# A change to a kernel

A Trainium2 kernel in raw Bass. Each change is traced through the code before it is run; then its result is given, and at the end why.

## The inputs

The reference program's inputs, by name, type and shape:

~~~text
x: float32 [3125, 256]
src: int32 [50000]
dst: int32 [50000]
edge_attr_64: float32 [50000, 64]
edge_weight: float32 [50000]
L0_gnn_W: float32 [512, 256]
L0_gnn_b: float32 [256]
L0_mix_wq: float32 [256, 256]
L0_mix_wk: float32 [256, 256]
L0_mix_wv: float32 [256, 256]
L0_mix_wo: float32 [256, 256]
L0_mix_bo: float32 [256]
L0_mix_ln_k_g: float32 [64]
L0_mix_ln_k_b: float32 [64]
L0_mix_ln_v_g: float32 [64]
L0_mix_ln_v_b: float32 [64]
L0_ffn_router_w: float32 [32, 256]
L0_ffn_router_b: float32 [32]
L0_ffn_W1: float32 [32, 256, 64]
L0_ffn_b1: float32 [32, 64]
L0_ffn_W2: float32 [32, 64, 256]
L0_ffn_b2: float32 [32, 256]
L1_gnn_W1: float32 [256, 256]
L1_gnn_b1: float32 [256]
L1_gnn_W2: float32 [256, 256]
L1_gnn_b2: float32 [256]
L1_gnn_W3: float32 [256, 256]
L1_gnn_b3: float32 [256]
L1_mix_t: float32 [4]
L1_mix_w_qkv: float32 [256, 384]
L1_mix_mem_kv: float32 [2, 4, 32, 4]
L1_mix_w_out: float32 [128, 256]
L1_mix_b_out: float32 [256]
L1_mix_g_out: float32 [256]
L1_mix_g_pre: float32 [256]
L1_ffn_attention_mask: float32 [8, 1, 1, 128]
L1_ffn_wr: float32 [256, 1]
L1_ffn_br: float32 [1]
L1_ffn_w1: float32 [256, 1024]
L1_ffn_b1: float32 [1024]
L1_ffn_w2: float32 [1024, 256]
L1_ffn_b2: float32 [256]
L2_gnn_eps: float32 []
L2_gnn_ee_w1: float32 [64, 256]
L2_gnn_ee_b1: float32 [256]
L2_gnn_ee_w2: float32 [256, 256]
L2_gnn_ee_b2: float32 [256]
L2_gnn_w1: float32 [256, 1024]
L2_gnn_b1: float32 [1024]
L2_gnn_g1: float32 [1024]
L2_gnn_be1: float32 [1024]
L2_gnn_w2: float32 [1024, 1024]
L2_gnn_b2: float32 [1024]
L2_gnn_g2: float32 [1024]
L2_gnn_be2: float32 [1024]
L2_gnn_w3: float32 [1024, 256]
L2_gnn_b3: float32 [256]
L2_gnn_bn_g: float32 [256]
L2_gnn_bn_b: float32 [256]
L2_mix_wq: float32 [256, 256]
L2_mix_bq: float32 [256]
L2_mix_wk: float32 [256, 256]
L2_mix_bk: float32 [256]
L2_mix_wv: float32 [256, 256]
L2_mix_bv: float32 [256]
L2_mix_wo: float32 [256, 256]
L2_mix_bo: float32 [256]
L2_ffn_sW1: float32 [256, 256]
L2_ffn_sb1: float32 [256]
L2_ffn_sW2: float32 [256, 128]
L2_ffn_sb2: float32 [128]
L2_ffn_sW3: float32 [128, 256]
L2_ffn_sb3: float32 [256]
L2_ffn_eW1: float32 [4, 256, 128]
L2_ffn_eb1: float32 [4, 128]
L2_ffn_eW2: float32 [4, 128, 64]
L2_ffn_eb2: float32 [4, 64]
L2_ffn_eW3: float32 [4, 64, 256]
L2_ffn_eb3: float32 [4, 256]
L2_ffn_gW: float32 [256, 4]
L2_ffn_gb: float32 [4]
L3_gnn_W_l: float32 [256, 256]
L3_gnn_b_l: float32 [256]
L3_gnn_W_r: float32 [256, 256]
L3_gnn_gamma: float32 [256]
L3_gnn_beta: float32 [256]
L3_mix_Wq: float32 [256, 256]
L3_mix_Wkv: float32 [512, 256]
L3_mix_Wproj: float32 [256, 256]
L3_mix_bproj: float32 [256]
L3_ffn_gate_w: float32 [256, 16]
L3_ffn_gate_b: float32 [16]
L3_ffn_w1: float32 [16, 256, 512]
L3_ffn_b1: float32 [16, 512]
L3_ffn_w2: float32 [16, 512, 256]
L3_ffn_b2: float32 [16, 256]
L3_ffn_gamma: float32 [256]
L3_ffn_beta: float32 [256]
~~~

## The kernel

This version passes the check below. Parts that the changes do not touch are left out, as marked.

~~~python
from contextlib import ExitStack
import numpy as np
import concourse.bass as bass
from concourse import mybir
F32, BF16, I32, I16 = mybir.dt.float32, mybir.dt.bfloat16, mybir.dt.int32, mybir.dt.int16
ALU = mybir.AluOpType
ACT = mybir.ActivationFunctionType
AX = mybir.AxisListType.X
NODES, D = 3125, 256
T, R = 25, 125
EDGES, CH = 50000, 128
BLK = 8
# ... lines 13 to 21 left out
TABLES = 4
FIVE = 5
EDIM = 64
# ... lines 25 to 44 left out
    def sb(self, name, shape, dt=F32):
        return self.stack.enter_context(self.nc.sbuf_tensor(f"{self.name}_{name}", shape, dt))
    def ps(self, name, shape, dt=F32):
        return self.stack.enter_context(self.nc.psum_tensor(f"{self.name}_{name}", shape, dt))
    def sem(self, name):
        self.sems.append(self.nc.alloc_semaphore(f"{self.name}_{name}"))
        return self.sems[-1]
    def block(self):
        return self.stack.enter_context(self.nc.Block())
def tiles(eng, body):
    with eng.Fori(0, T // 2) as i:
        body(2 * i, 0)
        body(2 * i + 1, 1)
    body(T - 1, 0)
# ... lines 59 to 92 left out
        last = k["A"][:].rearrange("p t n -> p (t n)").bitcast(I32)[:, 0:NB]
# ... lines 94 to 97 left out
        own = s.sb("own", [CH, 1])
# ... lines 99 to 101 left out
        most, before, coef = s.sb("most", [R, 1]), s.sb("before", [R, 2]), s.sb("coef", [R, 2, 7])
# ... lines 103 to 112 left out
        got = [spare[0:R, n * 3 * CH:(n + 1) * 3 * CH].bitcast(I32) for n in range(9)]
# ... lines 114 to 125 left out
        block = s.block()
# ... lines 127 to 230 left out
                dve.tensor_scalar(since[:, n, :], at["steps"], before[:, n:n + 1], None, ALU.is_ge)
                dve.tensor_scalar(tile_since[:, n, :], at["steps"][0:T, :], tile_before[:, n:n + 1], None, ALU.is_ge)
            dve.drain()
            for n in range(2):
                dve.tensor_tensor(since[:, 2 + n, :], since[:, n, :], at["steps"], ALU.mult)
                dve.tensor_tensor(tile_since[:, 2 + n, :], tile_since[:, n, :], at["steps"][0:T, :], ALU.mult)
# ... lines 237 to 294 left out
            pe.matmul(small[0:T, 3:4], at["tile_size"], first[:, 0:1], start=True, stop=True)
# ... lines 296 to 320 left out
def edges_and_counts(nc, d, k):
    LOTS = ((0, 6), (6, 6), (12, 5))
    SETS = ((0, 4, 2), (4, 4, 4), (8, 4, 7), (12, 4, 9), (16, 3, 12), (19, 3, 14), (22, 3, 16))
    NL, NS, RING, ROWS, STORED = len(LOTS), len(SETS), 6, 8, 5
# ... lines 325 to 332 left out
        w1 = s.sb("w1", [EDIM + 1, D])
# ... lines 334 to 339 left out
        earlier = s.sb("earlier", [CH, 6, CH])
# ... lines 341 to 346 left out
        S = [s.sb(f"S{b}", [CH, D])[:] for b in range(3)] + [flat_qkv[:, n * D:(n + 1) * D] for n in range(3)] + [k["fold"][:, n, :] for n in range(2)]
# ... lines 348 to 356 left out
            s.sem, ("loaded", "setup", "row_free", "lot_ready", "to_ready", "set_ready",
                    "P_ready", "P_kept", "hid_ready", "hid_kept", "S_ready", "S_kept", "sum_ready", "sum_kept", "ct_ready",
                    "ct_kept"))
# ... lines 360 to 362 left out
        block = s.block()
# ... lines 364 to 368 left out
            def fetch(at, l, q):
                a, n = LOTS[l][0] + 2 * q, min(2, LOTS[l][1] - 2 * q)
                to = slice(2 * q * CH, (2 * q + n) * CH)
                sp.dma_start(src_row[l][:, to], d["src_row"][:, bass.ds(at + a * CH, n * CH)].broadcast_to((CH, n * CH))
                             ).then_inc(row_in[l], 16)
                sp.dma_start(attr[l][:, to], d["attr"][:, bass.ds(at + a * CH, n * CH)]).then_inc(attr_in[l], 16)
# ... lines 375 to 549 left out
def rest_of_edges(nc, d, k):
    with Stage(nc, "rest") as s:
        iota_r, iota_h = s.sb("iota_r", [CH, R]), s.sb("iota_h", [CH, R], BF16)
        ahead_of, own = s.sb("ahead_of", [CH, CH]), s.sb("own", [CH, 1])
        tile_neg = s.sb("tile_neg", [128, T])
        w1 = s.sb("w1", [EDIM + 1, D])
# ... lines 556 to 561 left out
        to_dst, same, earlier = s.sb("to_dst", [CH, R]), s.sb("same", [CH, CH]), s.sb("earlier", [CH, CH])
        found, moved = s.sb("found", [CH, 1]), s.sb("moved", [CH, 1])
        row, row_q, row_i = s.sb("row", [CH, 1]), s.sb("row_q", [CH, 1]), s.sb("row_i", [CH, 1], I32)
        scatter_to = s.sb("scatter_to", [CH, 1], I32)
        place, onehot = s.sb("place", [CH, 10, R], BF16), s.sb("onehot", [CH, 10, R], BF16)
        P, S, hidden, hid_sum = s.sb("P", [R, CH]), s.sb("S", [CH, D]), s.sb("hidden", [CH, D + 1]), s.sb("hid_sum", [R, D])
# ... lines 568 to 574 left out
            s.sem, ("loaded", "setup", "fetched", "made", "P_ready", "P_kept", "hid_kept", "S_ready", "S_kept", "sum_ready",
                    "added", "to_ready", "hots", "ct_ready", "ct_kept", "landed", "stored", "started", "done"))
        block = s.block()
# ... lines 578 to 595 left out
                sp.dma_start(hid_sum[:].unsqueeze(1), k["hid_dram"][:, bass.ds(tile, 1), :]).then_inc(fetched, 16)
# ... lines 597 to 608 left out
                sp.dma_start(k["hid_dram"][:, bass.ds(tile, 1), :], hid_sum[:].unsqueeze(1)).then_inc(stored, 16)
# ... lines 610 to 631 left out
        def _(dve):
# ... lines 633 to 637 left out
            def body(i):
# ... lines 639 to 694 left out
                dve.drain().then_inc(hots, 1)
# ... lines 696 to 710 left out
        def _(act):
            act.wait_ge(setup, 1)
            def body(i):
                act.wait_ge(P_ready, 2 * i + 2)
                settle(act, started)
                act.activation(P[:], P_ps[:, 0:CH], ACT.Copy).then_inc(P_kept, 1)
# ... lines 717 to 719 left out
                act.activation(S[:], S_ps[:, 0:D], ACT.Copy).then_inc(S_kept, 1)
            every(act, body)
        @block.tensor
        def _(pe):
            pe.wait_ge(loaded, 112)
            pe.wait_ge(setup, 1)
            def body(i):
# ... lines 727 to 731 left out
                pe.matmul(hid_ps[:, 0:D], attr[:], w1[:], start=True, stop=True).then_inc(P_ready, 1)
                pe.wait_ge(P_kept, i + 1)
                settle(pe, started)
                pe.matmul(S_ps[:, 0:D], P[:], k["xn"][:, bass.ds(tile, 1), :].rearrange("p a n -> p (a n)"), start=True,
                          stop=True).then_inc(S_ready, 1)
# ... lines 737 to 739 left out
                pe.wait_ge(hots, i + 1)
                settle(pe, started)
                for l in range(5):
                    to = ct_ps[:, l * R:(l + 1) * R] if l < 4 else ct_ps4[:, 0:R]
                    for x in range(2):
                        counted = pe.matmul(to, place[:, 2 * l + x, :], onehot[:, 2 * l + x, :], start=(x == 0), stop=(x == 1),
# ... lines 746 to 759 stand in the diff
    first_in = outer.sem("first_in")
    with Stage(nc, "early") as s:
        block = s.block()
        @block.sync
        def _(sp):
            for b in range(FIVE):
                sp.dma_start(first[b], k["ct_dram"][b]).then_inc(first_in, 16)
    return first, first_in
def aggregate(nc, d, k, name, x3, first, first_in, source, factor=None, gcn=None):
    times = 3 if gcn else 1
    A, x, wide = k["A"], k["x"], D + 2
    with Stage(nc, name) as s:
# ... lines 772 to 775 left out
        based, one, rest_one, two, parts, over = map(s.sem, ("based", "one", "rest_one", "two", "parts", "over"))
# ... lines 777 to 779 left out
        if gcn:
            tail = k["xnT"][:].rearrange("p c n -> p (c n)")[:, 3 * T * CH // 2:]
            w3, mid = (tail[:, n * 2 * D:(n + 1) * 2 * D].rearrange("p (c n) -> p c n", c=2) for n in range(2))
# ... lines 783 to 785 left out
            b3, u1, u2 = (k["gates"][:, n * D:(n + 1) * D] for n in range(3))
# ... lines 787 to 790 left out
        block = s.block()
# ... lines 792 to 940 left out
    A, x, RING = k["A"], k["x"], 3
    with Stage(nc, name) as s:
        xt = [s.sb(f"xt{b}", [128, 2, R]) for b in range(RING)]
        pt = [s.ps(f"pt{b}", [128, 2, 256]) for b in range(RING)]
        out = [s.ps(f"out{b}", [R, 512]) for b in range(RING)]
        scaled, turned, xt_ready, out_ready, out_free = map(s.sem, ("scaled", "turned", "xt_ready", "out_ready", "out_free"))
        block = s.block()
        @block.scalar
        def _(act):
            for t in range(T):
                act.wait_ge(turned, t + 1)
                if t >= RING:
                    act.wait_ge(out_ready, t - RING + 1)
                act.activation(xt[t % RING][:], pt[t % RING][:, :, 0:R], ACT.Copy).then_inc(xt_ready, 1)
        @block.tensor
        def _(pe):
            def turn(t):
                pe.wait_ge(scaled, t + 1)
                if t >= RING:
                    pe.wait_ge(xt_ready, t - RING + 1)
                for c in range(2):
                    last = pe.transpose(pt[t % RING][:, c, 0:R], A[:, t, c * 128:(c + 1) * 128], k["ident"][0:R, 0:R])
                last.then_inc(turned, 1)
# ... lines 964 to 992 left out
        block = s.block()
# ... lines 994 to 1022 left out
        def _(act):
            act.wait_ge(var_ready, 1)
            act.activation(root[:], rv[:], ACT.Sqrt).then_inc(root_ready, 1)
def norm_turn(nc, d, k, name, source, rows_to, rms=False, x_in=None, xn_free=None):
    LOT = 5
# ... lines 1028 to 1034 left out
        pt = [s.ps(f"pt{b}", [128, 2, 256]) for b in range(4)]
        var_ready, root_ready, scaled, rows_ready, xr_ready, turned, pt_free = map(
            s.sem, ("var_ready", "root_ready", "scaled", "rows_ready", "xr_ready", "turned", "pt_free"))
        block = s.block()
# ... lines 1039 to 1069 left out
            def columns(i):
                for t in range(i * LOT, (i + 1) * LOT):
                    dve.wait_ge(turned, t + 1)
                    dve.tensor_copy(k["xnT"][:, :, t * R:(t + 1) * R], pt[t % 4][:, :, 0:R]).then_inc(pt_free, 1)
# ... lines 1074 to 1110 left out
def ln_sums(nc, d, k, name, wkv, heads):
    hd, G, LOT, RING = D // heads, 2 * heads, 3, 6
    lots = [(a, min(LOT, T - a)) for a in range(0, T, LOT)]
    FEW = 5
# ... lines 1115 to 1123 left out
        row, scaled = s.sb("row", [1, 2 * D]), s.sb("scaled", [128, 2, 128])
# ... lines 1125 to 1127 left out
         ranked) = map(s.sem, ("loaded", "setup", "centred", "kv_ready", "squared", "reduced", "var_ready", "root_ready", "z_ready",
                               "added", "summed", "done", "row_ready", "ranked"))
# ... lines 1130 to 1132 left out
        block = s.block()
# ... lines 1134 to 1265 left out
        bias = s.sb("bias", [R, 2 * D])
# ... lines 1267 to 1276 left out
        loaded, setup, kv_ready, kv_free, z_ready, z_free, part, root_ready, done = map(
            s.sem, ("loaded", "setup", "kv_ready", "kv_free", "z_ready", "z_free",
                    "part", "root_ready", "done"))
        block = s.block()
        @block.sync
        def _(sp):
            sp.dma_start(w[:], wkv).then_inc(loaded, 16)
            sp.dma_start(bias[:], bkv if bkv is not None else d["zero_row"]).then_inc(loaded, 16)
            sp.dma_start(gn[:], gain if gain is not None else d["zero_row"]).then_inc(loaded, 16)
            sp.dma_start(sh[:], shift if shift is not None else d["zero_row"]).then_inc(loaded, 16)
            sp.dma_start(mask[:], d["mask64"] if hd == 64 else d["mask32"]).then_inc(loaded, 16)
            sp.wait_ge(loaded, 80)
# ... lines 1289 to 1384 left out
        loaded, one, two, kept = map(s.sem, ("loaded", "one", "two", "kept"))
        block = s.block()
        dest = m1 if wq is not None else k["fold"]
        @block.sync
        def _(sp):
            sp.dma_start(woT[:], wo).then_inc(loaded, 16)
            sp.dma_start(wqs[:], wq if wq is not None else wo).then_inc(loaded, 16)
            sp.wait_ge(loaded, 32)
# ... lines 1393 to 1414 left out
def two_sources(nc, d, k, name, weight, bias, rows, finish, factors=None, zeroes=False):
# ... lines 1416 to 1418 left out
        xt = [s.sb(f"xt{b}", [128, 2, R]) for b in range(RING)]
        tmp = [s.sb(f"tmp{b}", [R, D]) for b in range(RING)]
        pt = [s.ps(f"pt{b}", [128, 2, 256]) for b in range(RING)]
        out = [s.ps(f"out{b}", [R, 512]) for b in range(RING)]
        loaded, scaled, turned, xt_ready, out_ready, out_free = map(
            s.sem, ("loaded", "scaled", "turned", "xt_ready", "out_ready", "out_free"))
        block = s.block()
# ... lines 1426 to 1459 left out
        def _(act):
            for t in range(T):
                act.wait_ge(turned, t + 1)
                if t >= RING:
                    act.wait_ge(out_ready, t - RING + 1)
                act.activation(xt[t % RING][:], pt[t % RING][:, :, 0:R], ACT.Copy).then_inc(xt_ready, 1)
# ... lines 1466 to 1484 left out
def linear_rows(nc, d, k, name, source, weight, nk, prepare, finish, n_out=D, vectors=(), temps=()):
    with Stage(nc, name) as s:
        w = s.sb("w", [128, nk, n_out])
        vec = [s.sb(f"vec{n}", [R, v[1]]) for n, v in enumerate(vectors)]
        tmp = [s.sb(f"tmp{n}", shape) for n, shape in enumerate(temps)]
        xs = [s.sb(f"xs{b}", [R, nk * 128]) for b in range(2)]
        xt = [s.sb(f"xt{b}", [128, nk, R]) for b in range(2)]
        pt = [s.ps(f"pt{b}", [128, 4, 128]) for b in range(2)]
        out = [s.ps(f"out{b}", [R, 512]) for b in range(2)]
        loaded, xs_ready, turned, xt_ready, out_ready, out_free = map(
            s.sem, ("loaded", "xs_ready", "turned", "xt_ready", "out_ready", "out_free"))
        block = s.block()
# ... lines 1497 to 1499 left out
        def _(sp):
            if in_dram:
                sp.dma_start(w[:], weight).then_inc(loaded, 16)
            for v, t in zip(vectors, vec):
                sp.dma_start(t[:], v[0]).then_inc(loaded, 16)
            sp.wait_ge(loaded, total)
        wt = w if in_dram else weight
        @block.scalar
        def _(act):
            act.wait_ge(loaded, total)
            def body(t, b):
                act.wait_ge(turned, t + 3)
                act.wait_ge(out_ready, t + 1)
                act.activation(xt[b][:], pt[b][:, 0:nk, 0:R], ACT.Copy).then_inc(xt_ready, 1)
            tiles(act, body)
        @block.tensor
        def _(pe):
# ... lines 1517 to 1519 left out
            def turn(t, b):
                pe.wait_ge(xs_ready, t + 1)
                pe.wait_ge(xt_ready, t + 1)
                for c in range(nk):
                    last = pe.transpose(pt[b][:, c, 0:R], xs[b][:, c * 128:(c + 1) * 128], k["ident"][0:R, 0:R])
                last.then_inc(turned, 1)
            def body(t, b):
                pe.wait_ge(xt_ready, t + 3)
                pe.wait_ge(out_free, t + 1)
                for c in range(nk):
                    last = pe.matmul(out[b][:, 0:n_out], xt[b][:, c, :], wt[:, c, :], start=(c == 0), stop=(c == nk - 1))
                last.then_inc(out_ready, 1)
            pe.sem_inc(xt_ready, 2)
            ahead(turn, body, False)(pe)
        @block.vector
        def _(dve):
            dve.wait_ge(loaded, total)
            dve.sem_inc(out_free, 2)
            def before(t, b):
                dve.wait_ge(turned, t + 1)
                prepare(dve, t, xs[b], vec, tmp)
                dve.drain().then_inc(xs_ready, 1)
            def body(t, b):
                dve.wait_ge(out_ready, t + 3)
                finish(dve, t, out[b][:, 0:n_out].rearrange("p (a n) -> p a n", a=1), vec, tmp)
                dve.drain().then_inc(out_free, 1)
            ahead(before, body, True)(dve)
def copy_in(source):
# ... lines 1548 to 1573 stand in the diff
        w = s.sb("w", [128, 2, n_out])
        bc = s.sb("bc", [R, n_out])
        out = [s.ps(f"out{b}", [R, 512]) for b in range(RING)]
        loaded, out_ready, out_free = map(s.sem, ("loaded", "out_ready", "out_free"))
        block = s.block()
        total = 16 * (1 + (bias is not None))
        @block.sync
        def _(sp):
            sp.dma_start(w[:], weight).then_inc(loaded, 16)
            if bias is not None:
                sp.dma_start(bc[:], bias).then_inc(loaded, 16)
            sp.wait_ge(loaded, total)
# ... lines 1586 to 1626 left out
        loaded, to_exp, exped = s.sem("loaded"), s.sem("to_exp"), s.sem("exped")
        block = s.block()
        soft = kind == "soft_two"
        @block.sync
        def _(sp):
            sp.dma_start(down[:].rearrange("p a n -> p (a n)"), d["down"][:, 32 - E:32]).then_inc(loaded, 16)
            sp.wait_ge(loaded, 16)
# ... lines 1634 to 1649 left out
            dve.tensor_copy(k["hots"][0][:, 0:T * E].rearrange("p (t e) -> p t e", e=E), one[:])
# ... lines 1651 to 1655 left out
            dve.tensor_copy(k["hots"][1][:, 0:T * E].rearrange("p (t e) -> p t e", e=E), two[:])
# ... lines 1657 to 1683 left out
def rank_gate(nc, d, k, name, keep):
    SHIFTS = (25, 18, 11, 4, 0)
# ... lines 1686 to 1879 left out
        def _(sp):
            sp.dma_start(above[:], d["above"]).then_inc(loaded, 16)
            sp.dma_start(numbers[:], d["numbers"]).then_inc(loaded, 16)
# ... lines 1883 to 1947 left out
def unsort_rows(nc, d, k, name, into, combine):
    LOT = 5
# ... lines 1950 to 1953 left out
        def _(pool):
            for t in range(T):
                for slot, to in enumerate(into):
                    pool.indirect_dma_start(to[:, t, :], None, k["result_dram"],
                                            bass.IndirectOffsetOnAxis(ap=k["pos"][:, t, slot:slot + 1], axis=0)
                                            ).then_inc(got[t // LOT], 16)
        @block.vector
        def _(dve):
            for i in range(T // LOT):
                dve.wait_ge(got[i], 16 * LOT * len(into))
                for t in range(i * LOT, (i + 1) * LOT):
                    combine(dve, t)
# ... lines 1966 to 2022 left out
            def turn(g):
                pe.wait_ge(x_in, 16 * g + 16)
                for c in range(2):
                    last = pe.transpose(pt[:, c, 0:128], xr[:, c * 128:(c + 1) * 128], k["ident"][:])
                last.then_inc(turned, 1)
# ... lines 2028 to 2125 left out
            def turn(g):
                pe.wait_ge(x_in[g % XB], 16 * (g // XB) + 16)
                if g >= 2:
                    pe.wait_ge(xT_ready, g - 1)
                for c in range(2):
                    last = pe.transpose(pt[g % 2][:, c, :], xr[g % XB][:, c * 128:(c + 1) * 128], k["ident"][:])
                last.then_inc(turned, 1)
# ... lines 2133 to 2204 left out
def softmax_keys(nc, d, k, name):
    C = 128
    with Stage(nc, name) as s:
# ... lines 2208 to 2230 left out
        def _(sp):
            for to, src in ((w, d["w_qkv"]), (g_pre, d["g_pre"]), (w_out, d["w_out"]), (mask, d["mask32"]),
                            (mem_k, d["mem_k"]), (mem_v, d["mem_v"])):
                sp.dma_start(to[:], src).then_inc(loaded, 16)
            sp.wait_ge(loaded, 96)
        @block.gpsimd
        def _(pool):
            def fetch(t, b):
                pool.wait_ge(kv_ready, t + 1)
                pool.tensor_copy(xt[b][:], k["xnT"][:, :, rows(t)]).then_inc(xt_ready, 1)
            tiles(pool, fetch)
# ... lines 2242 to 2262 left out
            def body(t, b):
                dve.wait_ge(kv_ready, t + 3)
                dve.wait_ge(used, t + 1)
                dve.tensor_copy(ks[b][:], kv_ps[b][0:R, 0:C])
                dve.tensor_copy(vs[b][:], kv_ps[b][0:R, C:2 * C])
                dve.drain().then_inc(kept, 1)
# ... lines 2269 to 2276 left out
        def _(act):
            act.wait_ge(low_ready, 1)
            act.activation(mem_e[:], mem_k[:], ACT.Exp, bias=low[:]).then_inc(mem_ready, 1)
            def body(t, b):
                act.wait_ge(kv_ready, t + 1)
                settle(act, started)
                act.activation(ke[b][:], keys[:, rows(t)], ACT.Exp, bias=low[:]).then_inc(ke_ready, 1)
            tiles(act, body)
        @block.tensor
        def _(pe):
# ... lines 2287 to 2297 left out
            pe.transpose(kv_ps[0][0:4, 0:C], mem_e[:], k["ident"][:]).then_inc(mem_turned, 1)
# ... lines 2299 to 2301 left out
            def make(t, b):
                pe.wait_ge(ke_ready, t + 1)
                pe.wait_ge(xt_ready, t + 1)
# ... lines 2305 to 2309 left out
            def add(t, b):
                pe.wait_ge(kept, t + 1)
                pe.matmul(acc[:, 0:C], vs[b][:], ks[b][:], start=False, stop=False, skip_group_check=True)
                pe.matmul(acc_sum[:, 0:1], ks[b][:], ones[:], start=False, stop=False,
                          skip_group_check=True).then_inc(used, 1)
# ... lines 2315 to 2318 left out
def batch(nc, name, sb_shapes, dve_steps, act_steps):
    with Stage(nc, name) as s:
        ts = [s.sb(f"t{n}", shape) for n, shape in enumerate(sb_shapes)]
        to_act, to_dve = s.sem("to_act"), s.sem("to_dve")
        block = s.block()
        @block.vector
        def _(dve):
            dve_steps(dve, ts, to_act, to_dve)
        @block.scalar
        def _(act):
            act_steps(act, ts, to_act, to_dve)
def mlp_ln(nc, d, k):
    H = 1024
    with Stage(nc, "mlp") as s:
        w2 = s.sb("w2", [128, 8, H])
# ... lines 2334 to 2343 stand in the diff
        stats, mv = s.sb("stats", [R, 2, 6]), s.sb("mv", [R, 2])
# ... lines 2345 to 2376 stand in the diff
                pe.wait_ge(zn_ready[layer], t + 1)
                for c in range(8):
                    last = pe.transpose(t_ps[:, c, 0:R], zn[layer][:, c * 128:(c + 1) * 128], k["ident"][0:R, 0:R])
# ... lines 2380 to 2412 stand in the diff
                act.wait_ge(inv_ready[layer], t + 1)
                act.activation(zn[layer][:], z[layer], ACT.Identity, bias=shift[layer][:],
                               scale=inv[layer][:]).then_inc(zn_ready[layer], 1)
            def relu(t, layer):
                g, be = ((g1, be1), (g2, be2))[layer]
                for c in range(8):
                    if c % 4 == 0:
# ... lines 2420 to 2441 stand in the diff
                    dve.wait_ge(h_ready[layer], 2 * t + (o + 1))
                    dve.tensor_tensor(z[layer][:, o * 512:(o + 1) * 512], h_ps[layer][:, o, :],
                                      bias[:, o * 512:(o + 1) * 512], ALU.add)
# ... lines 2445 to 2452 left out
                dve.drain()
                dve.scalar_tensor_tensor(shift[layer][:], mv[:, 0:1], -1.0, inv[layer][:], ALU.mult, ALU.mult)
# ... lines 2455 to 2473 stand in the diff
        ew1, ew2, ew3 = s.sb("ew1", [128, 4, 2, 128]), s.sb("ew2", [128, 4, 64]), s.sb("ew3", [65, 4, D])
        sb1, sb2 = s.sb("sb1", [128, 2]), s.sb("sb2", [128, 1])
# ... lines 2476 to 2479 left out
        sb3 = s.sb("sb3", [R, D])
        a_ps = [s.ps(f"a_ps{b}", [128, 512]) for b in range(2)]
        b_ps = s.ps("b_ps", [128, 512])
        o_ps = s.ps("o_ps", [R, 3, 512])
# ... lines 2484 to 2487 left out
        def _(sp):
            for to, name in ((sw1, "s_w1"), (sw2, "s_w2"), (sw3, "s_w3"), (ew1, "e_w1"), (ew2, "e_w2"), (ew3, "e_w3"),
                             (sb1, "s_b1"), (sb2, "s_b2"), (eb1, "e_b1"), (eb2, "e_b2"), (sb3, "sb3")):
                sp.dma_start(to[:], d[name]).then_inc(loaded, 16)
            sp.wait_ge(loaded, 176)
# ... lines 2493 to 2528 left out
        def _(act):
            act.wait_ge(loaded, 176)
            def group(t, g, n, p):
                for net in range(5):
                    m = 5 * n + net
                    act.wait_ge(one_ready, m + 1)
                    for o in range(2 if net == 0 else 1):
                        act.activation(h1[:, o, 0:g * R], a_ps[o][:, 0:g * R], ACT.Relu,
                                       bias=sb1[:, o:o + 1] if net == 0 else eb1[:, net - 1:net])
                    act.drain().then_inc(one_kept, 1)
                    act.wait_ge(two_ready, m + 1)
                    if net == 0:
                        act.activation(h2[:, 0:g * R], b_ps[:, 0:g * R], ACT.Relu, bias=sb2[:]).then_inc(two_kept, 1)
                    else:
                        act.activation(h2e[0:64, 0:g * R], b_ps[0:64, 0:g * R], ACT.Relu,
                                       bias=eb2[:, net - 1:net]).then_inc(two_kept, 1)
            groups(act, group)
        @block.vector
# ... lines 2547 to 2559 stand in the diff
                    dve.drain().then_inc(out_free, 1)
            groups(dve, group)
def mix_and_aggregate(nc, d, k, name, wkv, bkv, wq, bq, wo, bo, greatest, factor):
    STATIC, SLOT = 4 * FIVE, 14
    A, x, xn, xnT = k["A"], k["x"], k["xn"], k["xnT"]
    with Stage(nc, name) as s:
        flat_B = k["B"][:].rearrange("p t n -> p (t n)").bitcast(BF16)
# ... lines 2567 to 2570 left out
        w, bias, mask = s.sb("w", [128, 2, 2 * D]), s.sb("bias", [R, 2 * D]), s.sb("mask", [128, 128])
# ... lines 2572 to 2576 left out
        norm, inv = s.sb("norm", [R, 8, 1]), s.sb("inv", [R, 8, 1])
        xt = [qkv[:, b * 2 * R:(b + 1) * 2 * R].rearrange("p (c n) -> p c n", c=2) for b in range(2)]
# ... lines 2579 to 2581 left out
        pt, out = acc[2][:].rearrange("p (c n) -> p c n", c=2), acc[3:5]
        (w_in, loaded, setup, kv_ready, kv_kept, low_ready, exp_ready, z_ready, summed, added, based, one, rest_one, two, parts,
         acc_ready, acc_free, sums_done, kvT_ready, folded, fold_kept, q_ready, q_kept, q_low, q_exp, qs_ready, turned, xt_ready,
         out_ready, out_kept) = map(s.sem, (
# ... lines 2586 to 2588 left out
        first_in = [s.sem(f"first_in{g}") for g in range(5)]
# ... lines 2590 to 2597 left out
        def _(sp):
            sp.dma_start(w[:], wkv).then_inc(w_in, 16)
            sp.dma_start(bias[:], bkv if bkv is not None else d["zero_row"]).then_inc(w_in, 16)
            for g in range(5):
                part = slice(g * 5 * CH, (g + 1) * 5 * CH)
                for b in range(FIVE):
                    sp.dma_start(ct[b][:, part], k["ct_dram"][b][:, part]).then_inc(first_in[g], 16)
# ... lines 2605 to 2611 left out
            def fetch(i, b):
                sp.wait_ge(acc_ready, FIVE * i + (STATIC - FIVE + b + 1))
                sp.dma_start(ct[b], k["ct_dram"][bass.ds(FIVE * i + (STATIC + b), 1)].rearrange("a p n -> (a p) n")).then_inc(ct_in[b], 16)
# ... lines 2615 to 2746 left out
        def _(dve):
# ... lines 2748 to 2827 left out
            for n in range((STATIC - FIVE) * T):
                t, src = FIVE + n // T, n % T
                if n % SLOT == 0:
# ... lines 2831 to 2833 left out
                    if 2 <= u <= T + 1:
                        dve.wait_ge(out_ready, u - 1)
                        dve.wait_ge(based, u - 1)
# ... lines 2837 to 2859 left out
def scaled_steps(nc, d, k, name, source, func, steps, vectors=()):
    with Stage(nc, name) as s:
        vec = [s.sb(f"vec{n}", [R, v[1]]) for n, v in enumerate(vectors)]
# ... lines 2863 to 2865 left out
        def _(sp):
            for v, t in zip(vectors, vec):
                sp.dma_start(t[:], v[0]).then_inc(loaded, 16)
            if vectors:
                sp.wait_ge(loaded, 16 * len(vectors))
        @block.scalar
        def _(act):
            with act.Fori(0, T) as t:
                act.activation(source[:, bass.ds(t, 1), :].rearrange("p a n -> p (a n)"),
                               source[:, bass.ds(t, 1), :].rearrange("p a n -> p (a n)"), func,
                               bias=col(k["shift"], t), scale=col(k["scale"], t)).then_inc(scaled, 1)
        @block.vector
        def _(dve):
            if vectors:
                dve.wait_ge(loaded, 16 * len(vectors))
            with dve.Fori(0, T // 5) as i:
                dve.wait_ge(scaled, 5 * i + 5)
                to = lambda array: array[:, bass.ds(5 * i, 5), :]
                steps(dve, to(source), to, vec)
# ... lines 2885 to 2898 stand in the diff
        for n in ("rel_v", "src_v", "weight_v", "row_v", "moved_v"):
            k[n] = s.sb(n, [CH, T * SLOTS])
# ... lines 2901 to 2915 left out
    gates = k["gates"][:, 0:T * 32].rearrange("p (t e) -> p t e", e=32)
# ... lines 2917 to 2924 left out
def layer1(nc, d, k):
    x, xn, A, B = k["x"], k["xn"], k["A"], k["B"]
    def dve_steps(dve, ts, to_act, to_dve):
        dve.tensor_scalar(k["deg1"][:], k["deg"][:], 1.0, None, ALU.add)
        dve.tensor_scalar(ts[0][:], k["deg"][:], 1.0, None, ALU.max)
        dve.drain().then_inc(to_act, 1)
        dve.reciprocal(k["rdeg"][:], ts[0][:])
        dve.wait_ge(to_dve, 1)
        dve.reciprocal(k["dinv"][:], ts[1][:])
    def act_steps(act, ts, to_act, to_dve):
        act.wait_ge(to_act, 1)
        act.activation(ts[1][:], k["deg1"][:], ACT.Sqrt).then_inc(to_dve, 1)
# ... lines 2937 to 2942 left out
    def q_dve(dve, ts, to_act, to_dve):
# ... lines 2944 to 2947 left out
        dve.drain().then_inc(to_act, 1)
        dve.wait_ge(to_dve, 1)
# ... lines 2950 to 2954 left out
    def q_act(act, ts, to_act, to_dve):
        act.wait_ge(to_act, 1)
        act.activation(q, q, ACT.Exp).then_inc(to_dve, 1)
    with Stage(nc, "gcn") as s:
        first, first_in = load_first(nc, d, k, s)
# ... lines 2960 to 2964 left out
        def rms_add(dve, part, to, vec):
# ... lines 2966 to 2968 left out
            dve.tensor_tensor(part, part, to(xn), ALU.add)
            dve.drain()
            dve.tensor_tensor(to(x), to(x), part, ALU.add)
        scaled_steps(nc, d, k, "l1y", B, ACT.Identity, rms_add, vectors=[(d["m1_g"], D)])
        x3, w = s.sb("x3", [R, T, 3, D + 2], BF16), s.sb("w", [128, 2, D])
        aggregate(nc, d, k, "l1a", x3, first, first_in, xn, gcn=w)
        gcn_linear(nc, d, k, "l1w", w)
# ... lines 2976 to 2987 stand in the diff
    with Stage(nc, "eps") as s:
        raw, ready = s.sb("raw", [R, 1]), s.sem("ready")
        block = s.block()
        @block.sync
        def _(sp):
            sp.dma_start(raw[:], d["eps"]).then_inc(ready, 16)
        @block.vector
        def _(dve):
# ... lines 2996 to 3019 stand in the diff
    mix_and_aggregate(nc, d, k, "l3a", d["m3_wkv"], None, d["m3_wq"], None, d["m3_wo"], d["m3_bo"], True, None)
    def to_b(dve, t, row):
        dve.tensor_copy(B[:, t, :], row)
    two_sources(nc, d, k, "l3g", d["g3_w"], d["g3_b"], A, to_b, factors=k["rdeg"])
    row_stats(nc, d, k, "l3p", B, "norm")
    def unit(dve, part, to, vec):
# ... lines 3026 to 3029 left out
    gates = k["gates"][:, 0:T * 16].rearrange("p (t e) -> p t e", e=16)
# ... lines 3031 to 3075 left out
            def _(sp):
                sp.dma_start(out, k["x"][:]).then_inc(stored, 16)
                sp.wait_ge(stored, 16)
def lay_out(i):
    def row(v, n=R):
        return np.repeat(np.asarray(v).reshape(1, -1), n, axis=0)
    def chunks(w):
        w = np.asarray(w)
        return w.reshape(-1, 128, w.shape[1]).transpose(1, 0, 2)
    def columns(v, p=128):
        return np.asarray(v).reshape(-1, p).T
# ... lines 3087 to 3120 left out
    d = {
# ... lines 3122 to 3152 left out
        "f1_b1": columns(i["L1_ffn_b1"]),
        "f1_w2": np.asarray(i["L1_ffn_w2"]).reshape(2, 4, 128, D).transpose(0, 2, 1, 3),
        "f1_b2": row(i["L1_ffn_b2"]),
        "m2_wq": chunks(i["L2_mix_wq"]), "m2_bq": row(i["L2_mix_bq"]),
        "m2_wkv": chunks(join(i["L2_mix_wk"], i["L2_mix_wv"])),
        "m2_bkv": row(join(i["L2_mix_bk"], i["L2_mix_bv"], axis=0)),
# ... lines 3159 to 3165 stand in the diff
        "m_g2": columns(i["L2_gnn_g2"]), "m_be2": columns(i["L2_gnn_be2"]),
        "bn_g": row(i["L2_gnn_bn_g"]), "bn_b": row(i["L2_gnn_bn_b"]),
        "gW": chunks(i["L2_ffn_gW"]), "gb": row(i["L2_ffn_gb"]), "sb3": row(i["L2_ffn_sb3"]),
        "s_w1": chunks(i["L2_ffn_sW1"]), "s_w2": chunks(i["L2_ffn_sW2"]), "s_w3": i["L2_ffn_sW3"],
# ... lines 3170 to 3202 left out
~~~

## The check

Each version is built for the chip and then run in the instruction-level simulator with its race detector on. The run must end, and the outputs must be finite and agree with the reference within bounds. A version can fail by a data race, a semaphore race, a deadlock, NaN or inf, wrong values, a read of memory that it has not written, or a refusal by the build. The simulator fills memory that was never written with NaN and refuses most reads of bytes that still belong to an earlier tile.

## Change 1, to the kernel above

~~~diff
--- before.py
+++ after.py
@@ -746,14 +746,6 @@
                                             skip_group_check=True)
                 counted.then_inc(ct_ready, 1)
             every(pe, body)
-def load_hidden(nc, d, k):
-    with Stage(nc, "hidin") as s:
-        got = s.sem("got")
-        block = s.block()
-        @block.sync
-        def _(sp):
-            sp.dma_start(k["B"][:], k["hid_dram"]).then_inc(got, 16)
-            sp.wait_ge(got, 16)
 def load_first(nc, d, k, outer):
     spare = k["xnT"][0:R].rearrange("p c n -> p (c n)").bitcast(BF16)
     first = [spare[:, b * T * CH:(b + 1) * T * CH] for b in range(3)] + [outer.sb(f"first{b}", [R, T * CH], BF16)[:] for b in range(2)]
@@ -1548,26 +1540,19 @@
     def prepare(dve, t, xs, vec, tmp):
         dve.tensor_copy(xs[:].rearrange("p (a n) -> p a n", a=1), source[:, bass.ds(t, 1), :])
     return prepare
-def elementwise(nc, d, k, name, fn, vectors=(), temps=()):
+def whole_rows(nc, d, k, name, steps, vectors=()):
     with Stage(nc, name) as s:
         vec = [s.sb(f"vec{n}", [R, v[1]]) for n, v in enumerate(vectors)]
-        tmp = [[s.sb(f"tmp{n}{b}", shape) for n, shape in enumerate(temps)] for b in range(2)]
         loaded = s.sem("loaded")
         block = s.block()
         @block.sync
         def _(sp):
             for v, t in zip(vectors, vec):
                 sp.dma_start(t[:], v[0]).then_inc(loaded, 16)
-            if vectors:
-                sp.wait_ge(loaded, 16 * len(vectors))
         @block.vector
         def _(dve):
-            if vectors:
-                dve.wait_ge(loaded, 16 * len(vectors))
-            def body(t, b):
-                fn(dve, t, vec, tmp[b])
-                dve.drain()
-            tiles(dve, body)
+            dve.wait_ge(loaded, 16 * len(vectors))
+            steps(dve, vec)
 def project(nc, d, k, name, weight, n_out, into, bias=None, add=False):
     RING = 4
     with Stage(nc, name) as s:
@@ -2334,10 +2319,13 @@
         spare = k["xnT"][:].rearrange("p c n -> p (c n)")
         w1 = spare[:, 0:2 * H].rearrange("p (c n) -> p c n", c=2)
         w3 = spare[:, 2 * H:2 * H + 8 * D].rearrange("p (c n) -> p c n", c=8)
-        b1, b2, b3 = s.sb("b1", [R, H]), s.sb("b2", [R, H]), s.sb("b3", [R, 1, D])
+        b1, b2, b3, often = s.sb("b1", [R, H]), s.sb("b2", [R, H]), k["hots"][0][:, 0:D], k["hots"][0][:, D:2 * D]
         g1, be1, g2, be2 = (s.sb(n, [128, 8]) for n in ("g1", "be1", "g2", "be2"))
-        xs = k["hots"][0][:, 0:D]
-        xt = s.sb("xt", [128, 2, R])
+        ee_w, ee_b, own = s.sb("ee_w", [128, 2, D]), s.sb("ee_b", [128, 2]), s.sb("own", [128, 2])
+        hid = [k["gates"][:, n * D:(n + 1) * D] for n in range(3)]
+        columns_of = k["w_qkv"][:].rearrange("p c n -> p (c n)")
+        hidT = [columns_of[:, n * 2 * R:(n + 1) * 2 * R].rearrange("p (c n) -> p c n", c=2) for n in range(2)]
+        xt = [s.sb(f"xt{n}", [128, 2, R]) for n in range(2)]
         z = [spare[0:R, 2 * H + 8 * D + n * H:2 * H + 8 * D + (n + 1) * H] for n in range(2)]
         zn = [s.sb(f"zn{n}", [R, H]) for n in range(2)]
         hT = [s.sb(f"hT{n}", [128, 8, R]) for n in range(2)]
@@ -2345,32 +2333,62 @@
         v1, root, inv, shift = ([s.sb(f"{a}{n}", [R, 1]) for n in range(2)] for a in ("v1", "root", "inv", "shift"))
         h_ps = [s.ps(f"h_ps{n}", [R, 2, 512]) for n in range(2)]
         t_ps = s.ps("t_ps", [128, 8, 128])
-        pt = s.ps("pt", [128, 2, 256])
+        pt = s.ps("pt", [128, 4, 128])
         y_ps = s.ps("y_ps", [R, 512])
-        loaded, xs_ready, turned, xt_ready, y_ready = map(s.sem, ("loaded", "xs_ready", "turned", "xt_ready", "y_ready"))
+        (first_in, often_in, rest_in, owned, based, hid_turned, hidT_ready, summed, xt_ready, y_ready, y_kept) = map(
+            s.sem, ("first_in", "often_in", "rest_in", "owned", "based", "hid_turned", "hidT_ready", "summed", "xt_ready", "y_ready", "y_kept"))
+        w2_in = [s.sem(f"w2_in{n}") for n in range(4)]
+        hid_in = [s.sem(f"hid_in{n}") for n in range(3)]
         h_ready, var_ready, root_ready, inv_ready, zn_ready, zt_ready, hT_ready = (
             [s.sem(f"{a}{n}") for n in range(2)]
             for a in ("h_ready", "var_ready", "root_ready", "inv_ready", "zn_ready", "zt_ready", "hT_ready"))
         block = s.block()
         @block.sync
         def _(sp):
-            for to, name in ((w1, "m_w1"), (w2, "m_w2"), (w3, "m_w3"), (b1, "m_b1"), (b2, "m_b2"),
-                             (g1, "m_g1"), (be1, "m_be1"), (g2, "m_g2"), (be2, "m_be2")):
-                sp.dma_start(to[:], d[name]).then_inc(loaded, 16)
-            sp.dma_start(b3[:].rearrange("p a n -> p (a n)"), d["m_b3"]).then_inc(loaded, 16)
-            sp.wait_ge(loaded, 160)
+            def fetch(t):
+                if t >= 3:
+                    sp.wait_ge(hid_turned, t - 2)
+                sp.dma_start(hid[t % 3], k["hid_dram"][:, t, :]).then_inc(hid_in[t % 3], 16)
+            sp.dma_start(often, d["ee_b2"]).then_inc(often_in, 16)
+            for t in range(3):
+                fetch(t)
+            for to, name in ((ee_w, "ee_w2"), (ee_b, "ee_b1c")):
+                sp.dma_start(to[:], d[name]).then_inc(first_in, 16)
+            sp.dma_start(w1, d["m_w1"]).then_inc(first_in, 16)
+            for to, name in ((b1, "m_b1"), (g1, "m_g1"), (be1, "m_be1")):
+                sp.dma_start(to[:], d[name]).then_inc(first_in, 16)
+            for n in range(4):
+                sp.dma_start(w2[:, 2 * n:2 * n + 2, :], d["m_w2"][:, 2 * n:2 * n + 2, :]).then_inc(w2_in[n], 16)
+            for to, name in ((b2[:], "m_b2"), (g2[:], "m_g2"), (be2[:], "m_be2"), (b3, "m_b3")):
+                sp.dma_start(to, d[name]).then_inc(rest_in, 16)
+            sp.dma_start(w3, d["m_w3"]).then_inc(rest_in, 16)
+            for t in range(3, T):
+                fetch(t)
         @block.tensor
         def _(pe):
-            pe.wait_ge(loaded, 160)
+            def turn_hidden(t):
+                pe.wait_ge(hid_in[t % 3], 16 * (t // 3) + 16)
+                if t:
+                    pe.wait_ge(hidT_ready, t)
+                    pe.wait_ge(xt_ready, t)
+                for c in range(2):
+                    last = pe.transpose(pt[:, 2 + c, 0:R], hid[t % 3][:, c * 128:(c + 1) * 128], k["ident"][0:R, 0:R])
+                last.then_inc(hid_turned, 1)
+            def sum_columns(t):
+                pe.wait_ge(based, t + 1)
+                pe.wait_ge(hidT_ready, t + 1)
+                for c in range(2):
+                    part = slice(c * 128, (c + 1) * 128)
+                    pe.matmul(pt[:, c, 0:R], k["A"][:, t, part], k["ident"][0:R, 0:R], start=True, stop=False, skip_group_check=True)
+                    for i in range(2):
+                        last = pe.matmul(pt[:, c, 0:R], ee_w[:, i, part], hidT[t % 2][:, i, :], start=False, stop=(i == 1),
+                                         skip_group_check=True)
+                last.then_inc(summed, 1)
             def first_layer(t):
-                pe.wait_ge(xs_ready, t + 1)
-                for c in range(2):
-                    last = pe.transpose(pt[:, c, 0:R], xs[:, c * 128:(c + 1) * 128], k["ident"][0:R, 0:R])
-                last.then_inc(turned, 1)
                 pe.wait_ge(xt_ready, t + 1)
                 for o in range(2):
                     for c in range(2):
-                        last = pe.matmul(h_ps[0][:, o, :], xt[:, c, :], w1[:, c, o * 512:(o + 1) * 512],
+                        last = pe.matmul(h_ps[0][:, o, :], xt[t % 2][:, c, :], w1[:, c, o * 512:(o + 1) * 512],
                                          start=(c == 0), stop=(c == 1))
                     last.then_inc(h_ready[0], 1)
             def turn(t, layer):
@@ -2380,33 +2398,52 @@
                     if c % 4 == 3:
                         last.then_inc(zt_ready[layer], 1)
             def second_layer(t):
-                turn(t, 0)
                 for o in range(2):
                     for c in range(8):
+                        if t == 0 and o == 0 and c % 2 == 0:
+                            pe.wait_ge(w2_in[c // 2], 16)
                         if o == 0:
                             pe.wait_ge(hT_ready[0], 8 * t + (c + 1))
                         last = pe.matmul(h_ps[1][:, o, :], hT[0][:, c, :], w2[:, c, o * 512:(o + 1) * 512],
                                          start=(c == 0), stop=(c == 7))
                     last.then_inc(h_ready[1], 1)
             def last_layer(t):
-                turn(t, 1)
+                if t:
+                    pe.wait_ge(y_kept, t)
                 for c in range(8):
                     pe.wait_ge(hT_ready[1], 8 * t + (c + 1))
                     last = pe.matmul(y_ps[:, 0:D], hT[1][:, c, :], w3[:, c, :], start=(c == 0), stop=(c == 7))
                 last.then_inc(y_ready, 1)
+            turn_hidden(0)
+            pe.wait_ge(first_in, 96)
+            sum_columns(0)
+            turn_hidden(1)
             first_layer(0)
-            with pe.Fori(0, T - 1) as t:
+            pe.wait_ge(rest_in, 80)
+            for t in range(T):
+                turn(t, 0)
+                if t + 1 < T:
+                    sum_columns(t + 1)
                 second_layer(t)
-                first_layer(t + 1)
+                if t + 1 < T:
+                    first_layer(t + 1)
+                turn(t, 1)
+                if t + 2 < T:
+                    turn_hidden(t + 2)
                 last_layer(t)
-            second_layer(T - 1)
-            last_layer(T - 1)
         @block.scalar
         def _(act):
-            act.wait_ge(loaded, 160)
+            act.wait_ge(first_in, 96)
+            def hidden_columns(t):
+                act.wait_ge(hid_turned, t + 1)
+                if t >= 2:
+                    act.wait_ge(summed, t - 1)
+                for c in range(2):
+                    last = act.activation(hidT[t % 2][:, c, :], pt[:, 2 + c, 0:R], ACT.Identity, bias=own[:, c:c + 1])
+                last.then_inc(hidT_ready, 1)
             def columns(t):
-                act.wait_ge(turned, t + 1)
-                act.activation(xt[:], pt[:, :, 0:R], ACT.Copy).then_inc(xt_ready, 1)
+                act.wait_ge(summed, t + 1)
+                act.activation(xt[t % 2][:], pt[:, 0:2, 0:R], ACT.Copy).then_inc(xt_ready, 1)
             def normed(t, layer):
                 act.wait_ge(var_ready[layer], t + 1)
                 act.activation(root[layer][:], v1[layer][:], ACT.Sqrt).then_inc(root_ready[layer], 1)
@@ -2420,22 +2457,27 @@
                         act.wait_ge(zt_ready[layer], 2 * t + (c // 4 + 1))
                     act.activation(hT[layer][:, c, :], t_ps[:, c, 0:R], ACT.Relu, bias=be[:, c:c + 1],
                                    scale=g[:, c:c + 1]).then_inc(hT_ready[layer], 1)
+            act.wait_ge(owned, 1)
+            hidden_columns(0)
             columns(0)
+            hidden_columns(1)
             normed(0, 0)
-            with act.Fori(0, T - 1) as t:
+            act.wait_ge(rest_in, 80)
+            for t in range(T):
                 relu(t, 0)
-                columns(t + 1)
+                if t + 1 < T:
+                    columns(t + 1)
                 normed(t, 1)
                 relu(t, 1)
-                normed(t + 1, 0)
-            relu(T - 1, 0)
-            normed(T - 1, 1)
-            relu(T - 1, 1)
+                if t + 2 < T:
+                    hidden_columns(t + 2)
+                if t + 1 < T:
+                    normed(t + 1, 0)
         @block.vector
         def _(dve):
-            dve.wait_ge(loaded, 160)
-            def fetch(t):
-                dve.tensor_copy(xs.rearrange("p (a n) -> p a n", a=1), k["A"][:, bass.ds(t, 1), :]).then_inc(xs_ready, 1)
+            def base(t):
+                dve.scalar_tensor_tensor(k["A"][:, t, :], often, k["deg1"][:, t:t + 1], k["A"][:, t, :], ALU.mult,
+                                         ALU.add).then_inc(based, 1)
             def norm(t, layer):
                 bias = (b1, b2)[layer]
                 for o in range(2):
@@ -2455,19 +2497,23 @@
                 dve.drain().then_inc(inv_ready[layer], 1)
             def result(t):
                 dve.wait_ge(y_ready, t + 1)
-                row = y_ps[:, 0:D].rearrange("p (a n) -> p a n", a=1)
-                dve.tensor_tensor(k["B"][:, bass.ds(t, 1), :], row, b3[:], ALU.add)
-                dve.drain()
-                dve.tensor_tensor(k["B"][:, bass.ds(t, 1), :], k["B"][:, bass.ds(t, 1), :], k["xn"][:, bass.ds(t, 1), :], ALU.add)
-            fetch(0)
+                dve.tensor_tensor(k["B"][:, t, :], y_ps[:, 0:D], b3, ALU.add).then_inc(y_kept, 1)
+                dve.drain()
+                dve.tensor_tensor(k["B"][:, t, :], k["B"][:, t, :], k["xn"][:, t, :], ALU.add)
+            dve.wait_ge(often_in, 16)
+            for t in range(3):
+                base(t)
+            dve.wait_ge(first_in, 96)
+            dve.tensor_scalar(own[:], ee_b[:], 0.0, None, ALU.max).then_inc(owned, 1)
             norm(0, 0)
-            with dve.Fori(0, T - 1) as t:
-                fetch(t + 1)
+            dve.wait_ge(rest_in, 80)
+            for t in range(T):
                 norm(t, 1)
-                norm(t + 1, 0)
+                if t + 1 < T:
+                    norm(t + 1, 0)
                 result(t)
-            norm(T - 1, 1)
-            result(T - 1)
+                if t + 3 < T:
+                    base(t + 3)
 def small_experts(nc, d, k, into):
     with Stage(nc, "ffn2") as s:
         sw1, sw2, sw3 = s.sb("sw1", [128, 2, 256]), s.sb("sw2", [128, 2, 128]), s.sb("sw3", [128, D])
@@ -2547,13 +2593,15 @@
         def _(dve):
             dve.memset(h2e[64:65, :], 1.0).then_inc(out_free, 1)
             dve.wait_ge(loaded, 176)
+            dve.tensor_tensor(into[:], into[:], sb3[:].unsqueeze(1).broadcast_to((R, T, D)), ALU.add)
+            dve.drain()
             def group(t, g, n, p):
                 for net in range(5):
                     dve.wait_ge(out_ready, 5 * n + net + 1)
                     for j in range(g):
                         to = into[:, bass.ds(t + j, 1), :].rearrange("p a n -> p (a n)")
                         if net == 0:
-                            dve.tensor_tensor(to, o_ps[:, j, 0:D], sb3[:], ALU.add)
+                            dve.tensor_tensor(to, o_ps[:, j, 0:D], to, ALU.add)
                         else:
                             dve.scalar_tensor_tensor(to, o_ps[:, j, 0:D], k["gates"][:, bass.ds((t + j) * 4 + (net - 1), 1)],
                                                      to, ALU.mult, ALU.add)
@@ -2885,14 +2933,6 @@
                 dve.drain()
 def col(array, t):
     return array[:, bass.ds(t, 1), :].rearrange("p a n -> p (a n)")
-def add_to_x(nc, d, k, name, relu):
-    x, A = k["x"], k["A"]
-    def dve_steps(dve, ts, to_act, to_dve):
-        if relu:
-            dve.scalar_tensor_tensor(x[:], A[:], 0.0, x[:], ALU.max, ALU.add)
-        else:
-            dve.tensor_tensor(x[:], x[:], A[:], ALU.add)
-    batch(nc, name, [], dve_steps, lambda act, ts, to_act, to_dve: act.nop())
 def layer0(nc, d, k):
     x, xn, A = k["x"], k["xn"], k["A"]
     with Stage(nc, "edges") as s:
@@ -2976,12 +3016,13 @@
     norm_turn(nc, d, k, "l1u", x, xn)
     project(nc, d, k, "l1v", d["f1_wr"], 1, k["gates"][:, 0:T].rearrange("p (t e) -> p t e", e=1), d["f1_br"])
     rank_gate(nc, d, k, "l1i", NODES // 2 - 1)
-    def gated_bias(dve, t, vec, tmp):
-        dve.scalar_tensor_tensor(A[:, bass.ds(t, 1), :], vec[0][:].unsqueeze(1), k["gates"][:, bass.ds(2 * t, 1)],
-                                 xn[:, bass.ds(t, 1), :], ALU.mult, ALU.add)
-    elementwise(nc, d, k, "l1b", gated_bias, vectors=[(d["f1_b2"], D)])
-    experts(nc, d, k, "l1e", 2, 128, 4, ACT.Gelu_apprx_tanh, d["f1_w1"], d["f1_b1"], d["f1_w2"], A)
-    add_to_x(nc, d, k, "l1z", False)
+    def gated_bias(dve, vec):
+        dve.tensor_tensor(x[:], x[:], xn[:], ALU.add)
+        dve.drain()
+        for t in range(T):
+            dve.scalar_tensor_tensor(x[:, t, :], vec[0][:], k["gates"][:, 2 * t:2 * t + 1], x[:, t, :], ALU.mult, ALU.add)
+    whole_rows(nc, d, k, "l1b", gated_bias, vectors=[(d["f1_b2"], D)])
+    experts(nc, d, k, "l1e", 2, 128, 4, ACT.Gelu_apprx_tanh, d["f1_w1"], d["f1_b1"], d["f1_w2"], x)
 def layer2(nc, d, k):
     x, xn, A, B = k["x"], k["xn"], k["A"], k["B"]
     norm_turn(nc, d, k, "l2n", x, xn)
@@ -2996,24 +3037,13 @@
             dve.wait_ge(ready, 16)
             dve.tensor_scalar(k["eps2"][:], raw[:], 2.0, None, ALU.add)
     mix_and_aggregate(nc, d, k, "l2a", d["m2_wkv"], d["m2_bkv"], d["m2_wq"], d["m2_bq"], d["m2_wo"], d["m2_bo"], False, k["eps2"][:])
-    load_hidden(nc, d, k)
-    def self_hidden(dve, t, xs, vec, tmp):
-        dve.scalar_tensor_tensor(xs[:].unsqueeze(1), vec[0][:].unsqueeze(1), 0.0, B[:, bass.ds(t, 1), :], ALU.max, ALU.add)
-    def add_messages(dve, t, out, vec, tmp):
-        dve.tensor_tensor(tmp[0][:], out, A[:, bass.ds(t, 1), :], ALU.add)
-        dve.drain()
-        dve.scalar_tensor_tensor(A[:, bass.ds(t, 1), :], vec[1][:].unsqueeze(1), k["deg1"][:, bass.ds(t, 1)], tmp[0][:],
-                                 ALU.mult, ALU.add)
-    linear_rows(nc, d, k, "l2h", B, d["ee_w2"], 2, self_hidden, add_messages,
-                vectors=[(d["ee_b1"], D), (d["ee_b2"], D)], temps=[[R, 1, D]])
     mlp_ln(nc, d, k)
     add_affine(nc, d, k, "l2b", B, d["bn_g"], d["bn_b"], True)
     norm_turn(nc, d, k, "l2u", x, xn)
     gates = k["gates"][:, 0:T * 4].rearrange("p (t e) -> p t e", e=4)
     project(nc, d, k, "l2v", d["gW"], 4, gates, d["gb"])
     gate(nc, d, k, "l2i", 4, "soft_two")
-    small_experts(nc, d, k, A)
-    add_to_x(nc, d, k, "l2z", False)
+    small_experts(nc, d, k, x)
 def layer3(nc, d, k):
     x, xn, A, B = k["x"], k["xn"], k["A"], k["B"]
     norm_turn(nc, d, k, "l3n", x, xn)
@@ -3159,7 +3189,7 @@
         "m2_wo": chunks(i["L2_mix_wo"]), "m2_bo": row(i["L2_mix_bo"]),
         "eps": row(i["L2_gnn_eps"]),
         "ee_w1": join(i["L2_gnn_ee_w1"], np.asarray(i["L2_gnn_ee_b1"]).reshape(1, -1), axis=0),
-        "ee_b1": row(i["L2_gnn_ee_b1"]), "ee_w2": chunks(i["L2_gnn_ee_w2"]), "ee_b2": row(i["L2_gnn_ee_b2"]),
+        "ee_b1c": columns(i["L2_gnn_ee_b1"]), "ee_w2": chunks(i["L2_gnn_ee_w2"]), "ee_b2": row(i["L2_gnn_ee_b2"]),
         "m_w1": chunks(i["L2_gnn_w1"]), "m_w2": chunks(i["L2_gnn_w2"]), "m_w3": chunks(i["L2_gnn_w3"]),
         "m_b1": row(i["L2_gnn_b1"]), "m_b2": row(i["L2_gnn_b2"]), "m_b3": row(i["L2_gnn_b3"]),
         "m_g1": columns(i["L2_gnn_g1"]), "m_be1": columns(i["L2_gnn_be1"]),
~~~

### Trace

1. Hunks in order.
 - `load_hidden` goes; it filled `B` from `hid_dram`.
 - `elementwise` becomes `whole_rows`: one DVE callback, semaphore `loaded`.
 - `mlp_ln` buffers: `often` and `b3` in `hots[0]`, `hid` x3 in `gates`, `hidT` x2 in `w_qkv`, two `xt`, new `ee_w`, `ee_b`, `own`; `pt` is [128,4,128]; new semaphores are added.
 - SP, PE, ACT and DVE bodies are unrolled and take in the old `l2h` stage.
 - `small_experts` adds `sb3` to `into` first, and net 0 accumulates.
 - `add_to_x` goes; layer 1 and layer 2 pass `x` instead of `A`.
 - `lay_out`: `ee_b1` becomes `ee_b1c`.

2. Load counts. `first_in` gets `ee_w`, `ee_b`, `w1`, `b1`, `g1`, `be1`: 6 x 16 = 96, the awaited value. `rest_in` gets `b2`, `g2`, `be2`, `b3`, `w3`: 80. `often_in` gets one DMA, and each `w2_in[n]` one. Every wait asks for the full total, so no partial sum of two DMAs can meet it. PE waits both totals and the four `w2_in` before c = 0, 2, 4, 6; ACT waits both; DVE waits all three it needs. `sp.wait_ge` at the end is gone, but each DMA has a consumer that waits, so none outlives the stage.

3. Ring `hid`. `sp.wait_ge(hid_turned, t - 2)` for t = 3 asks for 1, that is tile 0 transposed. PE waits `hid_in[t % 3]` at `16 * (t // 3) + 16`: t = 3 wants 32 on slot 0, t = 24 wants 144 on slot 0, its ninth DMA. One DMA per slot is in flight. Width 3 x 256 = 768 fits `gates`, which is sliced to `T*32` = 800 elsewhere.

4. Is `pt` safe, being 4 x 128 x 4 = 2048 bytes, one bank, shared by two producers and an ACT reader? `turn_hidden(1)` waits `hidT_ready` 1 and `xt_ready` 1, so both earlier ACT reads are over. `sum_columns(1)` waits `hidT_ready` 2, so slots 2:4 have been read; `xt_ready` 1 was already met. Middle, t = 12: `turn_hidden(12)` waits 12 and 12; `sum_columns(12)` waits `hidT_ready` 13. Last: `sum_columns(24)` waits 25. ACT reads slots 0:2 after `summed`, and the next PE writer of the bank waits `xt_ready`. At the tail `first_layer(24)` waits `xt_ready` 25. No PE write meets an ACT read of that bank.

5. Accumulation bits. The c = 1 matmul with `start=True` clears the bits of the whole bank, the c = 0 columns included. Does that lose a partial sum? The c = 0 group has issued its three matmuls before c = 1 starts, and the Trainium skill, PSUM page, says clearing touches bits, not data. Transposes fall between calls, never inside. The closing order is the loop nest itself.

6. Algebra. `A` as stationary [125,128] with `ident` gives the transpose [128,125]. `ee_w[:, i, part]` against `hidT` [128,125] gives the transposed product. `ee_b` from `columns` is [128,2], matching `own[:, c:c+1]`. `base` adds `often * deg1`, the old `vec[1] * deg1` term. Max of the bias plus hidden is kept through `own`. Nothing is lost.

7. `hidT` and `xt` reuse. `hidden_columns(t)` waits `summed` t-1, so `sum_columns(t-2)` has read the slot. `columns(t)` waits `summed` t+1; on PE, `sum_columns(t)` follows `first_layer(t-2)`, and the skill's TensorE page has matmuls completing in program order. Closed.

8. Does one increment on the second ACT instruction of `hidden_columns` cover the first? `last.then_inc(hidT_ready, 1)` follows two activations with no drain. ScalarE's queue is strict FIFO by the skill, and an engine-attached update fires at completion; neither statement says outright that a later completion covers an earlier write. The two are equal in size and pipelined in order, so an escape is unlikely, but this is the thinnest ordering in the change.

9. Removed waits in `mlp_ln`. `t_ps`: `turn(t,1)` comes after `second_layer(t)`, which waits `hT_ready[0]` up to 8t+8, so ACT is done with it; `turn(t+1,0)` comes after `last_layer(t)`, which waits `hT_ready[1]`. `h_ps[0]`: `first_layer(t+1)` follows `turn(t,0)`, which waits `zn_ready[0]`. `h_ps[1]`: `second_layer(t+1)` follows `turn(t,1)`. `y_ps`: the new `y_kept` t is raised by the DVE read. All closed.

10. Deadlock. At t = 0 DVE does `base` 0 to 2, `own`, `norm(0,0)`. ACT waits `owned`, then `hidden_columns(0)`, `columns(0)`, `hidden_columns(1)`; PE supplies `hid_turned` 1, `summed` 1, `hid_turned` 2 in that order. In loop t, PE `sum_columns(t+1)` wants `based` t+2 (DVE has t+3) and `hidT_ready` t+2, given by ACT before `normed(t,0)`. PE `first_layer(t+1)` wants `columns(t+1)`, which ACT runs after `relu(t,0)`, fed by `turn(t,0)`. `turn_hidden(t+2)` follows `turn(t,1)`, as ACT's `relu(t,1)` precedes `hidden_columns(t+2)`. At t = 24 guards drop the extra calls on all engines alike. No cycle.

11. DVE. `base(t)` rewrites only tile t of `A`, before `based` lets PE read it; `often` sits apart from `b3` in `hots[0]`, 512 columns in all. `result` drains before rereading `B`. All operands are SBUF, or one PSUM input, from partition 0.

12. PSUM banks: `h_ps` 4, `t_ps` 2, `pt` 1, `y_ps` 1, total 8. SBUF grows about 2 KiB (`ee_w` 2048, `xt` 1000, `b3` removed 1024).

13. `whole_rows`: `x + xn`, drain, then 25 tile updates with `gates[:, 2t]`; `loaded` 16 is right for one vector. The body of `experts` is left out; its old use on a prefilled `A` shows that it adds into its target. In `small_experts`, `sb3` is covered by `loaded` 176, and a drain separates the bulk add from the groups; net 0 now reads `to`, one PSUM and one SBUF operand.

14. `hidT` in `w_qkv` and possible hidden callers of removed helpers rest on left-out lines; printed calls are all replaced.

15. Forecast: no fault follows from the printed lines. The riskiest new access is the shared `pt` bank, closed by `pe.wait_ge(xt_ready, t)` and `pe.wait_ge(hidT_ready, t + 1)`; the residual doubt is the undrained activation pair of step 8.

Verdict before the run: it passes the check (chance of passing: 77 in 100).

### Result

The version passed the check. It also gave the right result on a Trainium2 chip.

## Why change 1 passed

A near version failed with a data race:

~~~text
PsumBankConflict: PSUM bank conflict (core 0): Activation READ(mlp_pt) and the earlier PE WRITE(mlp_pt) both use PSUM bank 6, partitions 0-31, and nothing orders them: the earlier instruction is PE instruction #11818 and engine Activation is only synchronized with PE instructions through #11816.
Prior Instruction I-34152 :  PE Matmult out=[dt.float32@mlp_pt_set+384:[[512, 128], [1, 125]]] in=[dt.float32@all_ident_set:[[128, 125], [1, 125]], dt.float32@all_gates_set+384:[[800, 125], [1, 128]]] start_tensor_calc=True stop_tensor_calc=True is_transpose=True tile_size=(128, 128) tile_position=(0, 0)  update:S[mlp_hid_turned]++1
[cut]
~~~

From that version to this one:

~~~diff
--- before.py
+++ after.py
@@ -2371,5 +2371,5 @@
                 if t:
                     pe.wait_ge(hidT_ready, t)
-                    pe.wait_ge(xt_ready, t - 1)
+                    pe.wait_ge(xt_ready, t)
                 for c in range(2):
                     last = pe.transpose(pt[:, 2 + c, 0:R], hid[t % 3][:, c * 128:(c + 1) * 128], k["ident"][0:R, 0:R])
~~~

The easiest place to break is `pt`. At [128, 4, 128] it is 2048 bytes, one PSUM bank. PE writes `pt[:, 2 + c, 0:R]` in `turn_hidden` and `pt[:, c, 0:R]` in `sum_columns`, and ACT reads both halves.

PE runs `turn_hidden(0)`, `sum_columns(0)`, `turn_hidden(1)`. ACT's `columns(0)` reads `pt[:, 0:2, 0:R]` once `summed` is 1. So `turn_hidden(1)` must wait for that read, although it writes other columns. `pe.wait_ge(xt_ready, t)` asks for 1 there, and `columns(0)` raises it.

The near version asked for `t - 1`, which is 0 at t = 1. `hidT_ready` 1 comes before `columns(0)` on ACT, so nothing held the transposes. The message names a PE transpose into `mlp_pt_set+384` from `all_gates_set+384`, that is slot 1, c = 1. ACT was synchronized only through #11816, likely the last matmul of `sum_columns(0)`, two before #11818. The ACT read is likely `columns(0)`. For t of 2 and more, `first_layer(t - 1)` has already waited for `xt_ready` t.

The rule is the PSUM page's: different engines must be kept apart per bank and quadrant, whatever the columns. The message applies it.

The trace in hindsight. The forecast was right. Step 4 decided it: it gave `turn_hidden(1)` its waits, `hidT_ready` 1 and `xt_ready` 1, and concluded that both ACT reads were over; the near version lowers exactly the second. The checker's pass settles, for the simulator, step 8's doubt about two activations with one increment; the chip run gave the right result too, which is separate evidence. Step 13's claim that `experts` adds into its target was inferred from its old use, and step 14 rested on left-out lines; the right result on both agrees with them.

To carry over. When two PE write phases share one PSUM bank with an ACT reader, check for each write that the wait covers the reader of the other columns too, especially at the prologue trip, where no later-stage wait covers it.
